# A change to a kernel

A Trainium2 kernel in raw Bass. Each change is traced through the code before it is run; then its result is given, and at the end why.

## The inputs

The reference program's inputs, by name, type and shape:

~~~text
x: float32 [64, 128, 512]
ctx_2048: float32 [64, 128, 512]
L0_attn_Wq: float32 [512, 512]
L0_attn_bq: float32 [512]
L0_attn_Wk: float32 [512, 512]
L0_attn_bk: float32 [512]
L0_attn_Wv: float32 [512, 512]
L0_attn_bv: float32 [512]
L0_attn_Wo: float32 [512, 512]
L0_attn_bo: float32 [512]
L0_xattn_Wi: float32 [1536, 16]
L0_xattn_bi: float32 [16]
L0_xattn_Wf: float32 [1536, 16]
L0_xattn_bf: float32 [16]
L0_xattn_ln_scale: float32 [512]
L0_ffn_select_weight: float32 [8, 512, 8]
L0_ffn_select_mean_diff: float32 [8, 512]
L0_ffn_imp_center: float32 [8]
L0_ffn_imp_slope: float32 [8]
L0_ffn_lora_update: float32 [8, 512, 8]
L0_ffn_lora_degen: float32 [8, 512, 8]
L0_ffn_bias_w: float32 [8, 512]
L0_ffn_debias_w: float32 [8, 512]
~~~

## The kernel

This version passes the check below. Parts that the changes do not touch are left out, as marked.

~~~python
from collections import namedtuple
from contextlib import ExitStack
import concourse.bass as bass
from concourse import mybir
ALU = mybir.AluOpType
ACT = mybir.ActivationFunctionType
AX_X = mybir.AxisListType.X
F32 = mybir.dt.float32
F32R = mybir.dt.float32r
BF16 = mybir.dt.bfloat16
P = 128
NT = 64
E = 512
CH = E // P
H = 16
D = E // H
# ... lines 17 to 22 stand in the diff
NL = NX * NR + NX
LN_EPS = 1e-5
ML_EPS = 1e-6
LAGS = 6
PADS = 7
PEEL = 10
class Tile:
    def __init__(self, k, regs=None, dma=None, u=None):
        self.k, self.regs, self.dma, self.u = k, regs, dma, u
    def older(self, n):
        return Tile(self.k - n, self.regs, self.dma, self.u)
    def parity(self):
        return self.k % 2
    def real(self):
        return self.regs is not None or 0 <= self.k < NT
    def index(self):
        return self.k if self.u is None else self.u * 2 + self.k
def upto(tile, back=0):
    if tile.regs is None:
        return min(max(tile.k + 1 - back, 0), NT)
    return tile.regs[tile.k + 1 - back]
def upto_quarter(tile, j):
    if tile.regs is None:
        return 4 * tile.k + j + 1
    return tile.regs[("quarter", 4 * tile.k + j + 1)]
def landed(tile, pieces):
    if tile.dma is None:
        return 16 * pieces * (tile.k // 2 + 1)
    return tile.dma[(pieces, tile.k // 2 + 1)]
def stored(tile):
    return 16 * tile.k if tile.dma is None else tile.dma[("out", tile.k)]
def bass_decoder(nc, x, ctx, wq, wk, wv, wo, bqkv, bo, rope, ident, mask_l, mask_r, head_rows,
                 w_gate, b_gate, ln_scale, w_expert, debias, degen, expert_rows, out):
    with ExitStack() as stack:
        def sb(name, shape, dt=F32):
            return stack.enter_context(nc.sbuf_tensor(name, shape, dt))
        def sem(name):
            return stack.enter_context(nc.semaphore(name))
        w_high = [sb(f"w{n}_high", [P, CH, E], F32R) for n in "qkvo"]
        w_low = [sb(f"w{n}_low", [P, CH, E], F32R) for n in "qkvo"]
        bias3 = sb("bias3", [P, 3 * E], BF16)
        bias_mid = sb("bias_mid", [1, 3 * E], BF16)
        ones_bf = sb("ones_bf", [P, P], BF16)
# ... lines 66 to 77 stand in the diff
        wx_prod = sb("wx_prod", [P, CH, NW])
        wx_shift = sb("wx_shift", [P, NW])
        degen_sb = sb("degen_sb", [NL, E])
        xrow_sb = sb("xrow_sb", [P, 3, NX])
        half_neg = sb("half_neg", [P, H])
        zeros = sb("zeros", [H, P])
        xb = [sb(f"xb{i}", [P, E]) for i in range(2)]
        xr = [sb(f"xr{i}", [P, E]) for i in range(2)]
        x_high = sb("x_high", [P, CH, P], F32R)
        x_low = sb("x_low", [P, CH, P], F32R)
        QT = sb("QT", [P, E])
        KT = sb("KT", [P, E])
        VT = sb("VT", [P, E])
        VG = sb("VG", [P, CH, P])
# ... lines 92 to 99 left out
        st1 = sb("st1", [P, 6])
        mv1 = sb("mv1", [P, 2])
        ve1 = sb("ve1", [P, 1])
# ... lines 103 to 126 stand in the diff
        h_nn = sb("h_nn", [P, H])
        sq = sb("sq", [P, H, D])
        h_var = sb("h_var", [P, H])
        h_ve = sb("h_ve", [P, H])
        h_rs = sb("h_rs", [P, H])
        r2 = sb("r2", [P, E])
# ... lines 133 to 161 left out
        ve3 = sb("ve3", [P, 1])
        rs3 = sb("rs3", [P, 1])
        yo = sb("yo", [P, E])
# ... lines 165 to 176 stand in the diff
            gate_sb gmax_sb gkey_sb gkmax_sb oh_sb L_sb LT_ps LT_sb Y_ps y3_sb st3_sb mv3_sb
            ve3_sb rs3_sb yo_sb""".split()
        four = "Dx_sb Dm_sb C_sb".split()
        two = "x_in c_in r_in mb_in".split()
# ... lines 181 to 184 left out
        w_in = [[Dx[0][:, i].rearrange("p c n -> p (c n)") for i in range(CH)],
                [Dx[1][:, i].rearrange("p c n -> p (c n)") for i in range(CH)],
                [Mb[0][:, 4 * c:4 * c + 4, :].rearrange("p g n -> p (g n)") for c in range(CH)],
                [Mb[1][:, 4 * c:4 * c + 4, :].rearrange("p g n -> p (g n)") for c in range(CH)]]
        bias_in = [t[0:1, :] for t in (y3[0], y3[1], yo)]
# ... lines 190 to 196 stand in the diff
        ]
        CONST_IN = 16 * len(consts)
        def flat(t):
            return t[:].rearrange("p w v n -> p (w v n)")
        def chunks(t):
            return t[:].rearrange("p c n -> p (c n)")
        def edge(eng, t, *pairs):
            if t.regs is None:
                for semaphore, back in pairs:
                    eng.wait_ge(semaphore, upto(t, back))
        def steps(eng, step, stop=NT):
            for k in range(PEEL):
                step(Tile(k))
            with eng.Fori(PEEL // 2, stop // 2) as u:
                regs = {k: eng.snap(u * 2 + k) for k in range(-LAGS - 2, 3)}
                dma = {(n, k): eng.snap(u * (16 * n) + 16 * n * k) for n in (1, 4) for k in range(-1, 2)}
                dma |= {("out", k): eng.snap(u * 32 + 16 * k) for k in range(-LAGS, 2)}
                for k in range(2):
                    step(Tile(k, regs, dma, u))
            for k in range(stop, NT + LAGS):
                step(Tile(k))
        x_v = x.rearrange("b (u v w) e -> b w v u e", v=4, w=4)
# ... lines 219 to 224 stand in the diff
                for w in range(4):
                    rows = xb[t.parity()][32 * w:32 * w + 32, :]
                    sp.dma_start(rows, x_v[t.index(), w]).then_inc(
                        s.x_in[t.parity()], 16)
            def load_res(t):
                sp.dma_start(xr[t.parity()][:], x[t.index()]).then_inc(s.r_in[t.parity()], 16)
            def load_ctx(t):
                sp.dma_start(cb[t.parity()][:], ctx[t.index()]).then_inc(s.c_in[t.parity()], 16)
            def store(t):
                sp.wait_ge(s.yo_sb, upto(t))
                sp.dma_start(out[t.index()], yo[:]).then_inc(s.y_out, 16)
            def spread_M(t):
                sp.wait_ge(s.M_sb, upto(t))
                edge(sp, t, (s.Dx_sb[3], 2))
                sp.dma_start(m_dram[t.parity()], M_row[:]).then_inc(s.m_out, 16)
                sp.wait_ge(s.m_out, stored(t.older(-1)))
                sp.dma_start(Mb[t.parity()][:], m_dram[t.parity()].unsqueeze(0).broadcast_to([P, H, P])).then_inc(
# ... lines 242 to 244 left out
            load_ctx(Tile(0))
            for n, w in enumerate((wq, wk, wv, wo)):
                for c in range(CH):
                    sp.dma_start(w_in[n][c], w[c * P:(c + 1) * P]).then_inc(s.w_in, 16)
            load_x(Tile(1))
            def step(a):
                n2, n1, c, f = a.older(-2), a.older(-1), a.older(1), a.older(6)
                if n2.real():
# ... lines 253 to 266 stand in the diff
        def _(pe):
            mm = nc.tensor.matmul
            def transposes(dst, src):
                for c in range(CH):
                    last = nc.tensor.transpose(dst[:, c * P:(c + 1) * P], src[:, c * P:(c + 1) * P], id_sb[:])
# ... lines 272 to 285 stand in the diff
                    mm(bank[b][:], high[:, c, :], w_low[n][:, c, :], start=False, stop=False)
                for c in range(CH):
                    last = mm(bank[b][:], low[:, c, :], w_high[n][:, c, :], start=False, stop=c == CH - 1)
                return last
            def p_xT(t):
                pe.wait_ge(s.x_in[t.parity()], landed(t, 4))
                edge(pe, t, (s.cT_sb, 1), (s.r1_sb, 2), (s.x1T_sb, 2))
                transposes(bank[5], xb[t.parity()]).then_inc(s.xT_ps, 1)
            def p_q(t):
                if t.k == 0 and t.regs is None:
                    pe.wait_ge(s.low_set, 4)
                pe.wait_ge(s.xlow_sb, upto(t))
                edge(pe, t, (s.xhigh_sb, 0), (s.VT_sb, 1), (s.VG_sb, 1), (s.fn1_sb, 5))
                bias(4, 0)
# ... lines 300 to 315 stand in the diff
                transposes(bank[4], VT).then_inc(s.VG_ps, 1)
            def a_S(t):
                for j in range(4):
                    pe.wait_ge(s.C_sb[j], upto(t, 2))
                edge(pe, t, (s.QT_sb, 0), (s.KT_sb, 0), (s.Ohigh_sb, 1), (s.Olow_sb, 1))
                for w in range(4):
                    mm(quad[:, w, 0:P], pair_l[:], pair_r[:], start=True, stop=True, skip_group_check=True)
                for v in range(4):
                    for c in range(4):
                        cols = slice(v * P + 32 * c, v * P + 32 * c + 32)
                        for w in range(4):
                            rows = slice(32 * w, 32 * w + 32)
                            last = mm(quad[32 * c:32 * c + 32, w, 32 * v:32 * v + 32], QT[rows, cols], KT[rows, cols],
                                      start=False, stop=True, skip_group_check=True, tile_position=(32 * w, 32 * c))
                last.then_inc(s.S_ps, 1)
            def a_O(t):
                pe.wait_ge(s.pads_set, PADS)
                pe.wait_ge(s.PT_sb, upto(t))
                pe.wait_ge(s.VG_sb, upto(t))
                edge(pe, t, (s.sub_sb, 0), *[(s.C_sb[j], 2) for j in range(4)])
                for v in range(4):
                    for w in range(4):
                        for c in range(4):
                            rows = slice(32 * c, 32 * c + 32)
                            last = mm(quad[32 * w:32 * w + 32, c, 32 * v:32 * v + 32], VG[rows, v, 32 * w:32 * w + 32],
                                      PT[rows, w, v, :], start=True, stop=True, skip_group_check=True,
                                      tile_position=(32 * c, 32 * w))
                last.then_inc(s.O_ps, 1)
            def a_proj(t):
                pe.wait_ge(s.Olow_sb, upto(t))
                edge(pe, t, (s.Ohigh_sb, 0), (s.cT_sb, 0), (s.xlow_sb, -1), (s.x1T_sb, 1))
                high = O_high[:].rearrange("p (c n) -> p c n", n=P)
                low = O_low[:].rearrange("p (c n) -> p c n", n=P)
                product(5, high, low, 3, True).then_inc(s.proj_ps, 1)
            def m_cT(t):
# ... lines 351 to 381 stand in the diff
                edge(pe, t, (s.x1T_sb, 0), (s.cT_sb, 0), (s.sub_sb, -1), (s.Ohigh_sb, -1), (s.Olow_sb, -1))
                for n in range(CH):
                    for j in range(4):
                        rows = slice(32 * j, 32 * j + 32)
# ... lines 386 to 404 stand in the diff
                pe.wait_ge(s.QT_sb, upto(t, -4))
                edge(pe, t, (s.VT_sb, -3), (s.VG_sb, -3))
                for c in range(CH):
                    last = mm(bank[4][:, 0:NW], x2T[:, c, :], wx_sb[:, c, :], start=(c == 0), stop=(c == CH - 1))
                last.then_inc(s.F_ps, 1)
# ... lines 410 to 420 stand in the diff
            pe.wait_ge(s.pads_set, PADS)
            for c in range(CH):
                last = mm(bank[4][:, 0:NW], ones_f[:], wx_prod[:, c, :], start=(c == 0), stop=(c == CH - 1))
# ... lines 424 to 430 stand in the diff
                    m_gate(c)
# ... lines 432 to 449 stand in the diff
                    x_Y(g)
                if a.real():
                    p_xT(a)
# ... lines 453 to 472 left out
        def _(act):
            go = nc.scalar.activation
            def p_xT(t):
                act.wait_ge(s.xT_ps, upto(t))
                edge(act, t, (s.q_ps, 1), (s.k_ps, 1), (s.v_ps, 1))
                go(chunks(x_high), bank[5][:], ACT.Copy).then_inc(s.xhigh_sb, 1)
            def p_VG(t):
                act.wait_ge(s.VG_ps, upto(t))
                edge(act, t, (s.O_ps, 1))
                go(chunks(VG), bank[4][:], ACT.Copy).then_inc(s.VG_sb, 1)
            def a_exp(t):
                act.wait_ge(s.sub_sb, upto(t))
                edge(act, t, (s.sum_sb, 1), (s.PT_sb, 1))
                go(flat(ex), flat(ex), ACT.Exp).then_inc(s.ex_sb, 1)
            def a_O(t):
                act.wait_ge(s.O_ps, upto(t))
                edge(act, t, (s.proj_ps, 1))
                go(O_high[:].rearrange("p (g c n) -> p c g n", c=4, n=2),
# ... lines 491 to 510 stand in the diff
                act.wait_ge(s.gexp_sb, upto(t))
                edge(act, t, (s.logf_sb, 1))
# ... lines 513 to 526 stand in the diff
                              bias=a_col[t.parity()][:, h:h + 1], scale=-1.0)
                last.then_inc(s.Dx_sb[j], 1)
            def m_Hs(t):
# ... lines 530 to 542 stand in the diff
                go(chunks(x2T), bank[6][:], ACT.Copy).then_inc(s.x2T_sb, 1)
            def x_exp(t):
                act.wait_ge(s.fv_sb, upto(t))
                edge(act, t, (s.fe1_sb, 1))
                go(f_e[:], f_v[:], ACT.Exp, scale=-1.0).then_inc(s.fe_sb, 1)
            def x_LT(t):
                act.wait_ge(s.LT_ps, upto(t))
                edge(act, t, (s.Y_ps, 1))
                go(LT[:], bank[6][0:NL, 0:P], ACT.Copy).then_inc(s.LT_sb, 1)
# ... lines 552 to 555 left out
            for n in range(4):
                for c in range(CH):
                    last = go(w_high[n][:, c, :], w_in[n][c], ACT.Copy)
                last.then_inc(s.high_set, 1)
            act.wait_ge(s.low_set, 4)
            act.wait_ge(s.pads_set, PADS)
# ... lines 562 to 582 stand in the diff
                if e.real():
                    x_x2T(e)
                if c.real():
                    m_Dx(c, 3)
                if b.real():
                    m_x1T(b)
                    m_gs(b)
# ... lines 590 to 599 stand in the diff
            tt = nc.gpsimd.tensor_tensor
            def p_xres(t):
                pool.wait_ge(s.r_in[t.parity()], landed(t, 1))
                pool.wait_ge(s.r1_sb, upto(t, 2))
                tt(xr[t.parity()][:], xr[t.parity()][:], bo_sb[:], ALU.add).then_inc(s.xres_sb, 1)
            def a_scale(t):
                pool.wait_ge(s.rec_sb, upto(t))
                tt(ex[:], ex[:], w_rec[:].unsqueeze(3).broadcast_to([P, 4, 4, 32]), ALU.mult).then_inc(s.exn_sb, 1)
            def m_mask(t, j):
                pool.wait_ge(s.pads_set, PADS)
                pool.wait_ge(s.Dx_sb[j], upto(t))
# ... lines 611 to 616 stand in the diff
                tt(h_rs[:], h_ve[:], half_neg[:], ALU.pow).then_inc(s.hrs_sb, 1)
            def r_y2(t):
                pool.wait_ge(s.y1_sb, upto(t))
                tt(r2[:], r2[:], lns_sb[:], ALU.mult).then_inc(s.y2_sb, 1)
            def r_r2(t):
                pool.wait_ge(s.y2_sb, upto(t))
                edge(pool, t, (s.x1_sb, 0))
                tt(r2[:], r2[:], x1[t.parity()][:], ALU.add).then_inc(s.r2_sb, 1)
            def rsqrt(t, ve, rs, ve_sem, rs_sem, used):
                pool.wait_ge(ve_sem, upto(t))
                edge(pool, t, (used, 1))
# ... lines 628 to 635 stand in the diff
                last = tt(w_low[3][:, c, :], w_in[3][c], w_high[3][:, c, :], ALU.subtract)
            last.then_inc(s.low_set, 1)
            def step(a):
# ... lines 639 to 655 left out
                    r_pow(c)
                if f.real():
                    rsqrt(f, ve3, rs3, s.ve3_sb, s.rs3_sb, s.yo_sb)
# ... lines 659 to 664 stand in the diff
        def _(dve):
            tt = nc.vector.tensor_tensor
            ts = nc.vector.tensor_scalar
            stt = nc.vector.scalar_tensor_tensor
            red = nc.vector.tensor_reduce
            def turn(dst, b):
                return nc.vector.transpose(dst[:].rearrange("p (g h n) -> p h g n", h=H, n=2), bank[b][:])
            def p_QT(t):
                dve.wait_ge(s.q_ps, upto(t))
                edge(dve, t, (s.S_ps, 1))
                turn(QT, 4).then_inc(s.QT_sb, 1)
            def p_KT(t):
                dve.wait_ge(s.k_ps, upto(t))
                edge(dve, t, (s.S_ps, 1))
                turn(KT, 6).then_inc(s.KT_sb, 1)
            def p_VT(t):
                dve.wait_ge(s.v_ps, upto(t))
                edge(dve, t, (s.VG_ps, 1))
                turn(VT, 4).then_inc(s.VT_sb, 1)
            def p_low(t):
                dve.wait_ge(s.xhigh_sb, upto(t))
                edge(dve, t, (s.q_ps, 1), (s.k_ps, 1), (s.v_ps, 1))
                tt(chunks(x_low), bank[5][:], chunks(x_high), ALU.subtract).then_inc(s.xlow_sb, 1)
# ... lines 688 to 691 left out
            def a_sub(t):
                dve.wait_ge(s.max_sb, upto(t))
                edge(dve, t, (s.PT_sb, 1))
                tt(ex[:], scores, neg_max[:].unsqueeze(3).broadcast_to([P, 4, 4, 32]), ALU.add).then_inc(s.sub_sb, 1)
            def a_sum(t):
                dve.wait_ge(s.ex_sb, upto(t))
                red(w_sum[:], ex[:], AX_X, ALU.add).then_inc(s.sum_sb, 1)
# ... lines 699 to 706 left out
            def a_low(t):
                dve.wait_ge(s.Ohigh_sb, upto(t))
                edge(dve, t, (s.proj_ps, 1))
                tt(O_low[:].rearrange("p (g c n) -> p c g n", c=4, n=2),
                   quad[:, :, 0:P].rearrange("p c (g n) -> p c g n", n=2),
                   O_high[:].rearrange("p (g c n) -> p c g n", c=4, n=2), ALU.subtract).then_inc(s.Olow_sb, 1)
            def norm_stats(t, r, st, mv, ve, st_sem, mv_sem, ve_sem):
                edge(dve, t, (ve_sem, 1))
                nc.vector.bn_stats(st[:], r[:]).then_inc(st_sem, 1)
                dve.wait_ge(s.pads_set, PADS)
# ... lines 717 to 719 left out
                ts(ve[:], mv[:, 1:2], LN_EPS, None, ALU.add).then_inc(ve_sem, 1)
            def a_r1(t):
                dve.wait_ge(s.proj_ps, upto(t))
                dve.wait_ge(s.xres_sb, upto(t))
                tt(r1[:], bank[5][:], xr[t.parity()][:], ALU.add).then_inc(s.r1_sb, 1)
            def a_stats(t):
                dve.wait_ge(s.r1_sb, upto(t))
                edge(dve, t, (s.rs1_sb, 1))
                norm_stats(t, r1, st1, mv1, ve1, s.st1_sb, s.mv1_sb, s.ve1_sb)
            def a_x1(t):
                dve.wait_ge(s.rs1_sb, upto(t))
                edge(dve, t, (s.r2_sb, 2), (s.x1T_ps, 2))
                ts(x1[t.parity()][:], r1[:], mv1[:, 0:1], rs1[:], ALU.subtract, ALU.mult).then_inc(s.x1_sb, 1)
            def m_abs(t):
                dve.wait_ge(s.gs_sb, upto(t))
                edge(dve, t, (s.gexp_sb, 1))
                stt(out=g_abs[32:GW, :], in0=gs[32:GW, :], scalar=-1.0, in1=gs[32:GW, :], op0=ALU.mult,
                    op1=ALU.min).then_inc(s.gabs_sb, 1)
            def m_scan(t):
                dve.wait_ge(s.gln_sb, upto(t))
                stt(out=log_f[:], in0=gs[32:GW, :], scalar=0.0, in1=g_ln[32:GW, :], op0=ALU.min,
                    op1=ALU.subtract).then_inc(s.logf_sb, 1)
                dve.wait_ge(s.logf_sb, upto(t))
# ... lines 743 to 769 stand in the diff
                stt(out=h_nn[:], in0=h_n2[:], scalar=ML_EPS, in1=h_n2[:], op0=ALU.mult, op1=ALU.mult).then_inc(s.hnn_sb, 1)
            def r_var(t):
                dve.wait_ge(s.sq_sb, upto(t))
                red(h_var[:], sq[:], AX_X, ALU.add).then_inc(s.hvar_sb, 1)
                dve.wait_ge(s.hvar_sb, upto(t))
                dve.wait_ge(s.hnn_sb, upto(t))
                edge(dve, t, (s.hrs_sb, 1))
                stt(out=h_ve[:], in0=h_var[:], scalar=1.0 / D, in1=h_nn[:], op0=ALU.mult, op1=ALU.add).then_inc(s.hve_sb, 1)
# ... lines 778 to 785 stand in the diff
                norm_stats(t, r2, st2, mv2, ve2, s.st2_sb, s.mv2_sb, s.ve2_sb)
            def r_x2(t):
                dve.wait_ge(s.rs2_sb, upto(t))
                tt(rs2sq[:], rs2[:], rs2[:], ALU.mult).then_inc(s.rs2sq_sb, 1)
                dve.wait_ge(s.y3_sb, upto(t, 2))
                edge(dve, t, (s.x2T_ps, 2))
                ts(x2[t.parity()][:], r2[:], mv2[:, 0:1], rs2[:], ALU.subtract, ALU.mult)
                dve.wait_ge(s.rs2sq_sb, upto(t))
                ts(x2sq[t.parity()][:], mv2[:, 1:2], rs2sq[:], float(E), ALU.mult, ALU.mult).then_inc(s.x2_sb, 1)
            nw = NX * NR
            def x_shift(t):
                dve.wait_ge(s.F_ps, upto(t))
                edge(dve, t, (s.L_sb, 1), (s.fn2_sb, 1))
                tt(fz[:], bank[4][:, 0:2 * nw], wx_shift[:, 0:2 * nw], ALU.subtract).then_inc(s.fz_sb, 1)
                stt(out=f_n1[:], in0=bank[4][:, 2 * nw:NW], scalar=-2.0, in1=wx_shift[:, 2 * nw:NW],
                    op0=ALU.mult, op1=ALU.add).then_inc(s.fn1_sb, 1)
            def x_choose(t):
                dve.wait_ge(s.fz_sb, upto(t))
                tt(fz2[:], fz[:, 0:nw].rearrange("p (n r) -> p n r", r=NR),
                   fz[:, 0:nw].rearrange("p (n r) -> p n r", r=NR), ALU.mult).then_inc(s.fz2_sb, 1)
                dve.wait_ge(s.fn1_sb, upto(t))
                dve.wait_ge(s.x2_sb, upto(t))
                ts(f_n2[:], f_n1[:], x2sq[t.parity()][:], None, ALU.add).then_inc(s.fn2_sb, 1)
                dve.wait_ge(s.fz2_sb, upto(t))
                red(f_sc[:], fz2[:], AX_X, ALU.add)
# ... lines 811 to 813 left out
                tt(f_s[:], f_sc[:], f_n3[:], ALU.mult).then_inc(s.fs_sb, 1)
                dve.wait_ge(s.fs_sb, upto(t))
                tt(f_u[:], f_s[:], xrow_sb[:, 0, :], ALU.subtract).then_inc(s.fu_sb, 1)
                dve.wait_ge(s.fu_sb, upto(t))
                edge(dve, t, (s.fe_sb, 1))
                tt(f_v[:], f_u[:], xrow_sb[:, 1, :], ALU.mult).then_inc(s.fv_sb, 1)
            def x_gate(t):
                dve.wait_ge(s.fe_sb, upto(t))
                ts(f_e1[:], f_e[:], 1.0, None, ALU.add).then_inc(s.fe1_sb, 1)
# ... lines 823 to 827 left out
                stt(out=g_key[:], in0=gate[:], scalar=g_max[:], in1=xrow_sb[:, 2, :], op0=ALU.is_equal,
                    op1=ALU.mult).then_inc(s.gkey_sb, 1)
                edge(dve, t, (s.y3_sb, 2))
                ts(g_rest[t.parity()][:], g_max[:], -1.0, 2.0, ALU.mult, ALU.add)
# ... lines 832 to 835 left out
                ts(L[:, nw:NL], g_key[:], g_kmax[:], g_max[:], ALU.is_equal, ALU.mult).then_inc(s.oh_sb, 1)
                dve.wait_ge(s.oh_sb, upto(t))
                tt(L[:, 0:nw].rearrange("p (n r) -> p n r", r=NR),
                   fz[:, nw:2 * nw].rearrange("p (n r) -> p n r", r=NR),
                   L[:, nw:NL].unsqueeze(2).broadcast_to([P, NX, NR]), ALU.mult).then_inc(s.L_sb, 1)
            def x_y3(t):
# ... lines 842 to 844 left out
                stt(out=y3[t.parity()][:], in0=x2[t.parity()][:], scalar=g_rest[t.parity()][:], in1=bank[6][:],
                    op0=ALU.mult, op1=ALU.add).then_inc(s.y3_sb, 1)
            def x_stats(t):
                dve.wait_ge(s.y3_sb, upto(t))
                edge(dve, t, (s.rs3_sb, 1))
                norm_stats(t, y3[t.parity()], st3, mv3, ve3, s.st3_sb, s.mv3_sb, s.ve3_sb)
            def x_yo(t):
# ... lines 852 to 875 stand in the diff
            ts(bias_in[0], bias_in[0], float(D) ** -0.5, None, ALU.mult).then_inc(s.scale_set, 1)
            dve.wait_ge(s.scale_set, 1)
            for n in range(3):
# ... lines 879 to 881 left out
                tt(bias_rest[n], bias_in[n], bias3[0:1, cols], ALU.subtract).then_inc(s.bias_step, 1)
# ... lines 883 to 886 left out
                tt(bias3[64:65, cols], bias_rest[n], bias_mid[:, cols], ALU.subtract).then_inc(s.bias_step, 1)
            for c in range(CH):
                middle = wx_sb[:, c, 2 * nw:NW]
                tt(wx_prod[:, c, 0:nw].rearrange("p (n r) -> p n r", r=NR),
                   wx_sb[:, c, 0:nw].rearrange("p (n r) -> p n r", r=NR),
                   middle.unsqueeze(2).broadcast_to([P, NX, NR]), ALU.mult)
                last = tt(wx_prod[:, c, nw:2 * nw].rearrange("p (n r) -> p n r", r=NR),
                          wx_sb[:, c, nw:2 * nw].rearrange("p (n r) -> p n r", r=NR),
                          debias_sb[:, c, :].unsqueeze(2).broadcast_to([P, NX, NR]), ALU.mult)
            last.then_inc(s.prod_set, 1)
            tt(wx_prod[:, :, 2 * nw:NW], wx_sb[:, :, 2 * nw:NW], wx_sb[:, :, 2 * nw:NW],
               ALU.mult).then_inc(s.prod_set, 2)
            dve.wait_ge(s.shift_ps, 1)
            nc.vector.tensor_copy(wx_shift[:], bank[4][:, 0:NW]).then_inc(s.shift_set, 1)
            dve.wait_ge(s.shift_set, 1)
            for n in range(3):
                dve.wait_ge(s.high_set, n + 1)
                for c in range(CH):
                    last = tt(w_low[n][:, c, :], w_in[n][c], w_high[n][:, c, :], ALU.subtract)
                last.then_inc(s.low_set, 1)
# ... lines 907 to 959 left out
def kernel(**inputs):
# ... lines 961 to 965 left out
    pair = np.arange(E).reshape(H, D // 2, 2).transpose(0, 2, 1).reshape(E)
    token = np.arange(P) % 32 * 4 + np.arange(P) // 32
    inv = (1.0 / 10000.0 ** (np.arange(0, D, 2, dtype=np.float32) / np.float32(D))).astype(np.float32)
# ... lines 969 to 971 left out
    scale = D ** -0.5
    rope = np.stack([cos2 * scale, sin2 * scale, cos2, sin2], 1).astype(np.float32)
# ... lines 974 to 1016 left out
~~~

## The check

Each version is built for the chip and then run in the instruction-level simulator with its race detector on. The run must end, and the outputs must be finite and agree with the reference within bounds. A version can fail by a data race, a semaphore race, a deadlock, NaN or inf, wrong values, a read of memory that it has not written, or a refusal by the build. The simulator fills memory that was never written with NaN and refuses most reads of bytes that still belong to an earlier tile.

## Change 1, to the kernel above

~~~diff
--- before.py
+++ after.py
@@ -17,6 +17,8 @@
 HD = D + 1
 G = 16
 GW = 32 + H
+GM = 64 + H
+TW = P + 4
 NX = 8
 NR = 8
 NW = 2 * NX * NR + NX
@@ -66,12 +68,12 @@
         ones_f = sb("ones_f", [P, P])
         bo_sb = sb("bo_sb", [P, E])
         id_sb = sb("id_sb", [P, P])
-        center = sb("center", [P, P])
+        head_t = sb("head_t", [P, TW])
         pair_l = sb("pair_l", [33, P], BF16)
         pair_r = sb("pair_r", [33, P], BF16)
-        wg_sb = sb("wg_sb", [P, 3, CH, GW])
-        wg_ctx = sb("wg_ctx", [P, CH, GW])
-        bg_sb = sb("bg_sb", [GW, 1])
+        wg_sb = sb("wg_sb", [P, 3, CH, GM])
+        wg_ctx = sb("wg_ctx", [P, CH, GM])
+        bg_sb = sb("bg_sb", [GM, 1])
         lns_sb = sb("lns_sb", [P, E])
         wx_sb = sb("wx_sb", [P, CH, NW])
         debias_sb = sb("debias_sb", [P, CH, NX])
@@ -103,24 +105,23 @@
         rs1 = sb("rs1", [P, 1])
         x1 = [sb(f"x1_{i}", [P, E]) for i in range(2)]
         cb = [sb(f"cb{i}", [P, E]) for i in range(2)]
-        c1 = sb("c1", [P, H, HD])
+        c1 = [sb(f"c1_{i}", [P, H, D]) for i in range(2)]
         x1T = [sb(f"x1T{i}", [P, CH, P]) for i in range(2)]
         cT = [sb(f"cT{i}", [P, CH, P]) for i in range(2)]
-        gs = sb("gs", [GW, P])
+        gs = sb("gs", [GM, P])
         g_abs = sb("g_abs", [GW, P])
         g_exp = sb("g_exp", [GW, P])
         g_ln = sb("g_ln", [GW, P])
         log_f = sb("log_f", [H, P])
         Fs = sb("Fs", [H, P])
-        a_row = sb("a_row", [H, P])
         M_row = sb("M_row", [H, P])
-        FM = sb("FM", [H, P])
         Mb = [sb(f"Mb{i}", [P, H, P]) for i in range(2)]
-        a_col = [sb(f"a_col{i}", [P, H]) for i in range(2)]
+        a_col = [sb(f"a_col{i}", [P, GM]) for i in range(2)]
         eFM = [sb(f"eFM{i}", [P, H]) for i in range(2)]
         Dx = [sb(f"Dx{i}", [P, 4, CH, P]) for i in range(2)]
         m_dram = nc.dram_tensor("m_rows", (2, H, P), F32, kind="Internal").ap()
-        Hs = sb("Hs", [P, H, HD])
+        HT = sb("HT", [P, CH, P])
+        Hs = sb("Hs", [P, CH, TW])
         h_n0 = sb("h_n0", [P, H])
         h_n1 = sb("h_n1", [P, H])
         h_n2 = sb("h_n2", [P, H])
@@ -165,12 +166,12 @@
         quad = stack.enter_context(nc.psum_tensor("quad", [P, 4, 512], F32))
         bank = {i: stack.enter_context(nc.psum_tensor(f"bank{i}", [P, 512], F32)) for i in range(4, 8)}
         once = """const_in w_in bias_step prod_set shift_ps scale_set
-            shift_set pads_set high_set low_set center_set""".split()
+            shift_set pads_set high_set low_set center_set mean_set""".split()
         each = """xT_ps xhigh_sb xlow_sb q_ps k_ps v_ps QT_sb KT_sb VT_sb VG_ps VG_sb xres_sb
             S_ps max_sb sub_sb ex_sb sum_sb rec_sb exn_sb PT_sb
             O_ps Ohigh_sb Olow_sb proj_ps r1_sb st1_sb mv1_sb ve1_sb rs1_sb x1_sb
-            x1T_ps x1T_sb cT_ps cT_sb c1_ps c1_sb gate_ps gs_sb gabs_sb gexp_sb gln_sb logf_sb
-            Fs_sb a_sb M_sb FM_sb aT_ps acol_sb QK_ps H_ps Hs_sb sq_sb
+            x1T_ps x1T_sb cT_ps cT_sb c1_sb gate_ps gs_sb gabs_sb gexp_sb gln_sb logf_sb
+            Fs_sb a_sb M_sb FM_sb aT_ps acol_sb QK_ps HT_ps HT_sb H_ps Hs_sb sq_sb
             hn0_sb hn1_sb hn2_sb hnn_sb hvar_sb hve_sb hrs_sb y1_sb y2_sb r2_sb
             st2_sb mv2_sb ve2_sb rs2_sb x2_sb rs2sq_sb
             x2T_ps x2T_sb F_ps fz_sb fz2_sb fn1_sb fn2_sb fn3_sb fs_sb fu_sb fv_sb fe_sb fe1_sb
@@ -190,7 +191,7 @@
         bias_rest = [t[0:1, :] for t in (x1[0], x1[1], x2[0])]
         consts = [
             *[(bias_in[n], bqkv[:, n * E:(n + 1) * E]) for n in range(3)], (bo_sb[:], bo.broadcast_to([P, E])), (id_sb[:], ident),
-            (wg_sb[:], w_gate.rearrange("(m c p) n -> p m c n", p=P, c=CH)), (bg_sb[:], b_gate),
+            (wg_sb[:, :, :, 0:GW], w_gate.rearrange("(m c p) n -> p m c n", p=P, c=CH)), (bg_sb[0:GW], b_gate),
             (lns_sb[:], ln_scale.broadcast_to([P, E])), (wx_sb[:], w_expert.rearrange("(c p) n -> p c n", p=P)),
             (debias_sb[:], debias.rearrange("(c p) n -> p c n", p=P)), (degen_sb[:], degen),
             (xrow_sb[:], expert_rows.unsqueeze(0).broadcast_to([P, 3, NX])),
@@ -219,6 +220,7 @@
         block = stack.enter_context(nc.Block())
         @block.sync
         def _(sp):
+            sp.wait_ge(s.center_set, 1)
             for dst, src in consts:
                 sp.dma_start(dst, src).then_inc(s.const_in, 16)
             def load_x(t):
@@ -253,14 +255,15 @@
                     sp.wait_ge(s.xT_ps, upto(n2, 2))
                     load_x(n2)
                 if n1.real():
-                    sp.wait_ge(s.cT_ps, upto(n1, 2))
-                    load_ctx(n1)
                     sp.wait_ge(s.r1_sb, upto(n1, 2))
                     load_res(n1)
                 if f.real():
                     store(f)
                 if c.real():
                     spread_M(c)
+                if n1.real():
+                    sp.wait_ge(s.c1_sb, upto(n1, 2))
+                    load_ctx(n1)
             steps(sp, step, NT - 2)
             sp.wait_ge(s.y_out, 16 * NT)
         @block.tensor
@@ -272,14 +275,6 @@
                 return last
             def bias(b, n):
                 mm(bank[b][:], ones_bf[:], bias3[:, n * E:(n + 1) * E], start=True, stop=False)
-            def high_part(b, high, n, lo, hi):
-                for c in range(lo, hi):
-                    mm(bank[b][:], high[:, c, :], w_high[n][:, c, :], start=False, stop=False)
-                    mm(bank[b][:], high[:, c, :], w_low[n][:, c, :], start=False, stop=False)
-            def low_part(b, low, n):
-                for c in range(CH):
-                    last = mm(bank[b][:], low[:, c, :], w_high[n][:, c, :], start=False, stop=c == CH - 1)
-                return last
             def product(b, high, low, n, first):
                 for c in range(CH):
                     mm(bank[b][:], high[:, c, :], w_high[n][:, c, :], start=first and c == 0, stop=False)
@@ -300,16 +295,14 @@
                 product(4, x_high, x_low, 0, False).then_inc(s.q_ps, 1)
             def p_k(t):
                 pe.wait_ge(s.x2T_sb, upto(t, 4))
-                edge(pe, t, (s.xhigh_sb, 0), (s.xlow_sb, 0), (s.Hs_sb, 3), (s.acol_sb, 2), (s.y3_sb, 6), (s.LT_sb, 6))
+                edge(pe, t, (s.xhigh_sb, 0), (s.xlow_sb, 0), (s.Hs_sb, 3), (s.y3_sb, 6), (s.LT_sb, 6))
                 bias(6, 1)
                 product(6, x_high, x_low, 1, False).then_inc(s.k_ps, 1)
             def p_v(t):
-                edge(pe, t, (s.xhigh_sb, 0), (s.xlow_sb, 0), (s.VG_sb, 1), (s.QT_sb, 0), (s.fn1_sb, 4))
+                pe.wait_ge(s.fn1_sb, upto(t, 4))
+                edge(pe, t, (s.xhigh_sb, 0), (s.xlow_sb, 0), (s.VG_sb, 1), (s.QT_sb, 0))
                 bias(4, 2)
-                high_part(4, x_high, 2, 0, 2)
-            def p_v_rest(t):
-                high_part(4, x_high, 2, 2, CH)
-                low_part(4, x_low, 2).then_inc(s.v_ps, 1)
+                product(4, x_high, x_low, 2, False).then_inc(s.v_ps, 1)
             def p_VG(t):
                 pe.wait_ge(s.VT_sb, upto(t))
                 edge(pe, t, (s.QT_sb, 0), (s.fn1_sb, 4))
@@ -351,31 +344,24 @@
                 pe.wait_ge(s.c_in[t.parity()], landed(t, 1))
                 edge(pe, t, (s.xlow_sb, 0), (s.r1_sb, 1), (s.x1T_sb, 1))
                 transposes(bank[5], cb[t.parity()]).then_inc(s.cT_ps, 1)
-            def m_c1(t):
-                edge(pe, t, (s.cT_sb, 0), (s.gs_sb, 0), (s.Hs_sb, 1))
-                for c in range(CH):
-                    last = mm(bank[7][:, c * P:(c + 1) * P], cT[t.parity()][:, c, :], center[:], start=True, stop=True)
-                last.then_inc(s.c1_ps, 1)
             def m_x1T(t):
                 pe.wait_ge(s.x1_sb, upto(t))
                 edge(pe, t, (s.cT_sb, 0), (s.xlow_sb, -1), (s.r1_sb, 0))
                 transposes(bank[5], x1[t.parity()]).then_inc(s.x1T_ps, 1)
             def m_gate(t):
                 pe.wait_ge(s.x1T_sb, upto(t))
-                edge(pe, t, (s.cT_sb, 0), (s.c1_sb, 1), (s.Hs_sb, 2))
+                edge(pe, t, (s.cT_sb, 0), (s.acol_sb, 1), (s.Hs_sb, 2))
                 for n in range(CH):
-                    mm(bank[7][0:GW, 0:P], wg_sb[:, 0, n, :], x1T[t.parity()][:, n, :], start=(n == 0), stop=False)
+                    mm(bank[7][0:GM, 0:P], wg_sb[:, 0, n, :], x1T[t.parity()][:, n, :], start=(n == 0), stop=False)
                 for n in range(CH):
-                    last = mm(bank[7][0:GW, 0:P], wg_ctx[:, n, :], cT[t.parity()][:, n, :], start=False,
+                    last = mm(bank[7][0:GM, 0:P], wg_ctx[:, n, :], cT[t.parity()][:, n, :], start=False,
                               stop=(n == CH - 1))
                 last.then_inc(s.gate_ps, 1)
             def m_aT(t):
-                pe.wait_ge(s.pads_set, PADS)
                 pe.wait_ge(s.FM_sb, upto(t))
                 pe.wait_ge(s.Hs_sb, upto(t, 1))
-                edge(pe, t, (s.y3_sb, 5), (s.x2T_sb, 3), (s.KT_sb, -1), (s.LT_sb, 4))
-                nc.tensor.transpose(bank[6][:, 0:H], a_row[:], id_sb[0:H, 0:H])
-                nc.tensor.transpose(bank[6][:, H:2 * H], FM[:], id_sb[0:H, 0:H]).then_inc(s.aT_ps, 1)
+                edge(pe, t, (s.gs_sb, 0), (s.a_sb, 0), (s.HT_sb, 1))
+                nc.tensor.transpose(bank[7][:, 0:GM], gs[:], id_sb[0:GM, 0:GM]).then_inc(s.aT_ps, 1)
             def m_QK(t):
                 for j in range(3):
                     pe.wait_ge(s.Dm_sb[j], upto(t))
@@ -386,19 +372,29 @@
                         last = mm(quad[:, j, n * P:(n + 1) * P], cT[t.parity()][rows, n, :], x1T[t.parity()][rows, n, :],
                                   start=True, stop=True)
                 last.then_inc(s.QK_ps, 1)
-            def m_H(t):
-                pe.wait_ge(s.LT_sb, upto(t, 3))
+            def m_HT(t):
+                pe.wait_ge(s.c1_sb, upto(t))
                 for j in range(4):
                     pe.wait_ge(s.C_sb[j], upto(t))
-                edge(pe, t, (s.c1_sb, 0), (s.acol_sb, 0), (s.y3_sb, 4), (s.x2T_sb, 2), (s.KT_sb, -2), (s.gs_sb, -1))
-            def heads(t, lo, hi):
-                for h in range(lo, hi):
-                    last = mm(bank[6 + h // 8][:, (h % 8) * HD:(h % 8 + 1) * HD], Dx[t.parity()][:, h % 4, h // 4, :],
-                              c1[:, h, :], start=True, stop=True)
-                return last
+                pe.wait_ge(s.gs_sb, upto(t, -1))
+                edge(pe, t, (s.Hs_sb, 1), (s.acol_sb, 0))
+                for n in range(CH):
+                    for j in range(4):
+                        last = mm(bank[7][32 * j:32 * j + 32, n * P:(n + 1) * P], c1[t.parity()][:, 4 * n + j, :],
+                                  Dx[t.parity()][:, j, n, :], start=True, stop=True, skip_group_check=True,
+                                  tile_position=(0, 32 * j))
+                last.then_inc(s.HT_ps, 1)
+            def m_H(t):
+                pe.wait_ge(s.HT_sb, upto(t))
+                pe.wait_ge(s.LT_sb, upto(t, 3))
+                edge(pe, t, (s.y3_sb, 4), (s.x2T_sb, 2), (s.KT_sb, -2))
+                for n in range(CH):
+                    last = mm(bank[6 + n // 2][:, (n % 2) * TW:(n % 2 + 1) * TW], HT[:, n, :], head_t[:],
+                              start=True, stop=True)
+                last.then_inc(s.H_ps, 1)
             def x_x2T(t):
                 pe.wait_ge(s.x2_sb, upto(t))
-                edge(pe, t, (s.Hs_sb, -1), (s.acol_sb, -2), (s.y3_sb, 2), (s.KT_sb, -3), (s.LT_sb, 2))
+                edge(pe, t, (s.Hs_sb, -1), (s.y3_sb, 2), (s.KT_sb, -3), (s.LT_sb, 2))
                 transposes(bank[6], x2[t.parity()]).then_inc(s.x2T_ps, 1)
             def x_F(t):
                 pe.wait_ge(s.x2T_sb, upto(t))
@@ -410,11 +406,11 @@
             def x_LT(t):
                 pe.wait_ge(s.L_sb, upto(t))
                 pe.wait_ge(s.KT_sb, upto(t, -5))
-                edge(pe, t, (s.Hs_sb, -2), (s.acol_sb, -3), (s.y3_sb, 1), (s.x2T_sb, -1))
+                edge(pe, t, (s.Hs_sb, -2), (s.y3_sb, 1), (s.x2T_sb, -1))
                 nc.tensor.transpose(bank[6][0:NL, 0:P], L[:], id_sb[:]).then_inc(s.LT_ps, 1)
             def x_Y(t):
-                pe.wait_ge(s.acol_sb, upto(t, -4))
-                edge(pe, t, (s.LT_sb, 0), (s.Hs_sb, -3), (s.x2T_sb, -1), (s.KT_sb, -5))
+                pe.wait_ge(s.Hs_sb, upto(t, -3))
+                edge(pe, t, (s.LT_sb, 0), (s.x2T_sb, -1), (s.KT_sb, -5))
                 mm(bank[6][:], LT[:], degen_sb[:], start=True, stop=True).then_inc(s.Y_ps, 1)
             pe.wait_ge(s.const_in, CONST_IN)
             pe.wait_ge(s.prod_set, 3)
@@ -424,7 +420,8 @@
             last.then_inc(s.shift_ps, 1)
             pe.wait_ge(s.shift_set, 1)
             pe.wait_ge(s.bias_step, 15)
-            pe.wait_ge(s.center_set, 11)
+            pe.wait_ge(s.center_set, 12)
+            pe.wait_ge(s.mean_set, 6)
             def step(a):
                 b, c, d, e, f, g = [a.older(n) for n in range(1, 7)]
                 if c.real():
@@ -432,18 +429,15 @@
                 if b.real():
                     a_S(b)
                 if d.real():
-                    m_H(d)
-                    heads(d, 0, 5)
+                    m_HT(d)
                 if b.real():
                     p_v(b)
                 if d.real():
-                    heads(d, 5, H).then_inc(s.H_ps, 1)
-                if b.real():
-                    p_v_rest(b)
+                    m_H(d)
+                if b.real():
                     m_cT(b)
                 if c.real():
                     m_aT(c)
-                    m_c1(c)
                 if b.real():
                     p_VG(b)
                 if g.real():
@@ -491,20 +485,20 @@
                    quad[:, :, 0:P].rearrange("p c (g n) -> p c g n", n=2), ACT.Copy).then_inc(s.Ohigh_sb, 1)
             def m_cT(t):
                 act.wait_ge(s.cT_ps, upto(t))
-                edge(act, t, (s.c1_ps, 2), (s.gate_ps, 2), (s.QK_ps, 2))
+                edge(act, t, (s.gate_ps, 2), (s.QK_ps, 2))
                 go(chunks(cT[t.parity()]), bank[5][:], ACT.Copy).then_inc(s.cT_sb, 1)
-            def m_c1(t):
-                act.wait_ge(s.c1_ps, upto(t))
+            def m_HT(t):
+                act.wait_ge(s.HT_ps, upto(t))
                 edge(act, t, (s.H_ps, 1))
-                go(c1[:, :, 0:D], bank[7][:].rearrange("p (h d) -> p h d", d=D), ACT.Copy).then_inc(s.c1_sb, 1)
+                go(chunks(HT), bank[7][:], ACT.Copy).then_inc(s.HT_sb, 1)
             def m_x1T(t):
                 act.wait_ge(s.x1T_ps, upto(t))
                 edge(act, t, (s.gate_ps, 2), (s.QK_ps, 2))
                 go(chunks(x1T[t.parity()]), bank[5][:], ACT.Copy).then_inc(s.x1T_sb, 1)
             def m_gs(t):
                 act.wait_ge(s.gate_ps, upto(t))
-                edge(act, t, (s.gabs_sb, 1), (s.logf_sb, 1), (s.a_sb, 1))
-                go(gs[:], bank[7][0:GW, 0:P], ACT.Identity, bias=bg_sb[:]).then_inc(s.gs_sb, 1)
+                edge(act, t, (s.aT_ps, 1))
+                go(gs[:], bank[7][0:GM, 0:P], ACT.Identity, bias=bg_sb[:]).then_inc(s.gs_sb, 1)
             def m_softplus(t):
                 act.wait_ge(s.gabs_sb, upto(t))
                 go(g_exp[32:GW, :], g_abs[32:GW, :], ACT.Exp).then_inc(s.gexp_sb, 1)
@@ -513,14 +507,14 @@
                 go(g_ln[32:GW, :], g_exp[32:GW, :], ACT.Ln, bias=1.0).then_inc(s.gln_sb, 1)
             def m_acol(t):
                 act.wait_ge(s.aT_ps, upto(t))
-                edge(act, t, (s.hn0_sb, 2))
-                go(a_col[t.parity()][:], bank[6][:, 0:H], ACT.Copy)
-                go(eFM[t.parity()][:], bank[6][:, H:2 * H], ACT.Exp, scale=-1.0).then_inc(s.acol_sb, 1)
+                edge(act, t, (s.hn0_sb, 2), (s.c1_sb, 2))
+                go(a_col[t.parity()][:], bank[7][:, 0:GM], ACT.Copy)
+                go(eFM[t.parity()][:], bank[7][:, 32:32 + H], ACT.Exp, scale=-1.0).then_inc(s.acol_sb, 1)
             def m_Dx(t, j):
                 if j == 2:
                     act.wait_ge(s.mb_in[t.parity()], landed(t, 1))
                     act.wait_ge(s.acol_sb, upto(t))
-                    act.wait_ge(s.H_ps, upto(t, 2))
+                    act.wait_ge(s.HT_ps, upto(t, 2))
                 for n in range(CH):
                     h = 4 * n + j
                     last = go(Dx[t.parity()][:, j, n, :], Mb[t.parity()][:, h, :], ACT.Exp,
@@ -530,13 +524,13 @@
                 act.wait_ge(s.H_ps, upto(t))
                 edge(act, t, (s.hn1_sb, 1), (s.y1_sb, 1))
                 for m in range(2):
-                    last = go(Hs[:, 8 * m:8 * m + 8, :], bank[6 + m][:, 0:8 * HD].rearrange("p (h d) -> p h d", d=HD),
+                    last = go(Hs[:, 2 * m:2 * m + 2, :], bank[6 + m][:, 0:2 * TW].rearrange("p (c n) -> p c n", n=TW),
                               ACT.Copy)
                 last.then_inc(s.Hs_sb, 1)
             def r_sq(t):
                 act.wait_ge(s.Hs_sb, upto(t))
                 edge(act, t, (s.hvar_sb, 1))
-                go(sq[:], Hs[:, :, 0:D], ACT.Square).then_inc(s.sq_sb, 1)
+                go(sq[:].rearrange("p (c j) d -> p c (j d)", j=4), Hs[:, :, 0:P], ACT.Square).then_inc(s.sq_sb, 1)
             def x_x2T(t):
                 act.wait_ge(s.x2T_ps, upto(t))
                 edge(act, t, (s.F_ps, 1))
@@ -562,21 +556,22 @@
             def step(a):
                 b, c, d, e, f = [a.older(n) for n in range(1, 6)]
                 if d.real():
+                    m_Hs(d)
+                if b.real():
+                    m_cT(b)
+                if d.real():
                     r_sq(d)
                 if f.real():
                     x_exp(f)
                 if b.real():
-                    m_cT(b)
+                    p_VG(b)
                 if c.real():
                     m_acol(c)
-                if b.real():
-                    p_VG(b)
                 if a.real():
                     p_xT(a)
                 if b.real():
                     a_O(b)
                 if c.real():
-                    m_c1(c)
                     m_Dx(c, 2)
                     m_Dx(c, 0)
                     m_Dx(c, 1)
@@ -590,10 +585,10 @@
                     m_softplus(b)
                 if f.real():
                     x_LT(f)
+                if c.real():
+                    m_HT(c)
                 if a.real():
                     a_exp(a)
-                if c.real():
-                    m_Hs(c)
             steps(act, step)
         @block.gpsimd
         def _(pool):
@@ -611,6 +606,13 @@
                 nc.gpsimd.affine_select(Dx[t.parity()][:, j], Dx[t.parity()][:, j], compare_op=ALU.is_ge, fill=0.0, base=0,
                                         pattern=[[0, CH], [1, P]],
                                         channel_multiplier=-1).then_inc(s.Dm_sb[j], 1)
+            def m_c1(t):
+                pool.wait_ge(s.acol_sb, upto(t))
+                pool.wait_ge(s.c_in[t.parity()], landed(t, 1))
+                pool.wait_ge(s.HT_ps, upto(t, 2))
+                tt(c1[t.parity()][:, :, 0:D - 1], cb[t.parity()][:].rearrange("p (h d) -> p h d", d=D)[:, :, 0:D - 1],
+                   a_col[t.parity()][:, 64:GM].unsqueeze(2).broadcast_to([P, H, D - 1]),
+                   ALU.subtract).then_inc(s.c1_sb, 1)
             def r_pow(t):
                 pool.wait_ge(s.hve_sb, upto(t))
                 edge(pool, t, (s.y1_sb, 1))
@@ -628,8 +630,17 @@
                 tt(rs[:], ve[:], half_neg[:, 0:1], ALU.pow).then_inc(rs_sem, 1)
             pool.wait_ge(s.const_in, CONST_IN)
             nc.gpsimd.memset(half_neg[:], -0.5).then_inc(s.pads_set, 1)
-            nc.gpsimd.memset(c1[:], 1.0).then_inc(s.pads_set, 1)
-            tt(wg_ctx[:], wg_sb[:, 1], wg_sb[:, 2], ALU.add).then_inc(s.pads_set, 1)
+            for i in range(2):
+                last = nc.gpsimd.memset(c1[i][:], 1.0)
+            last.then_inc(s.pads_set, 1)
+            nc.gpsimd.memset(wg_sb[:, 0, :, GW:GM], 0.0).then_inc(s.mean_set, 1)
+            nc.gpsimd.memset(wg_ctx[:, :, GW:GM], 0.0).then_inc(s.mean_set, 1)
+            for j in range(4):
+                pool.wait_ge(s.mean_set, 2 + j)
+                place = wg_ctx[32 * j:32 * j + 32].rearrange("p c n -> p (c n)")[:, 64 + j:CH * GM:GM + 4]
+                nc.gpsimd.memset(place, 1.0 / D).then_inc(s.mean_set, 1)
+            pool.wait_ge(s.mean_set, 6)
+            tt(wg_ctx[:, :, 0:GW], wg_sb[:, 1, :, 0:GW], wg_sb[:, 2, :, 0:GW], ALU.add).then_inc(s.pads_set, 1)
             pool.wait_ge(s.pads_set, PADS)
             pool.wait_ge(s.high_set, 4)
             for c in range(CH):
@@ -659,6 +670,7 @@
                 if c.real():
                     r_y2(c)
                 if b.real():
+                    m_c1(b)
                     m_mask(b, 2)
             steps(pool, step)
         @block.vector
@@ -743,27 +755,28 @@
                 nc.vector.tensor_tensor_scan(Fs[:], log_f[:], zeros[:], 0.0, ALU.add,
                                              ALU.add).then_inc(s.Fs_sb, 1)
                 dve.wait_ge(s.Fs_sb, upto(t))
-                edge(dve, t, (s.aT_ps, 1))
-                tt(a_row[:], gs[0:H, :], Fs[:], ALU.subtract).then_inc(s.a_sb, 1)
+                tt(gs[0:H, :], gs[0:H, :], Fs[:], ALU.subtract).then_inc(s.a_sb, 1)
                 dve.wait_ge(s.a_sb, upto(t))
                 if t.regs is not None or t.k >= 1:
                     dve.wait_ge(s.m_out, stored(t))
-                nc.vector.tensor_tensor_scan(M_row[:], a_row[:], a_row[:], -3.0e38, ALU.max,
+                nc.vector.tensor_tensor_scan(M_row[:], gs[0:H, :], gs[0:H, :], -3.0e38, ALU.max,
                                              ALU.max).then_inc(s.M_sb, 1)
                 dve.wait_ge(s.M_sb, upto(t))
-                tt(FM[:], Fs[:], M_row[:], ALU.add).then_inc(s.FM_sb, 1)
+                tt(gs[32:GW, :], Fs[:], M_row[:], ALU.add).then_inc(s.FM_sb, 1)
             def m_C(t, j):
                 dve.wait_ge(s.QK_ps, upto(t))
                 dve.wait_ge(s.Dm_sb[j], upto(t))
                 stt(out=Dx[t.parity()][:, j], in0=quad[:, j, :].rearrange("p (c n) -> p c n", n=P),
                     scalar=float(D) ** -0.5, in1=Dx[t.parity()][:, j], op0=ALU.mult, op1=ALU.mult).then_inc(s.C_sb[j], 1)
+            def quads(t):
+                return t[:].rearrange("p (c j) -> p c j", j=4)
             def r_norm(t):
                 dve.wait_ge(s.Hs_sb, upto(t))
                 dve.wait_ge(s.acol_sb, upto(t))
-                stt(out=h_n0[:], in0=Hs[:, :, D], scalar=-1.0, in1=eFM[t.parity()][:], op0=ALU.mult,
+                stt(out=quads(h_n0), in0=Hs[:, :, P:TW], scalar=-1.0, in1=quads(eFM[t.parity()]), op0=ALU.mult,
                     op1=ALU.max).then_inc(s.hn0_sb, 1)
                 dve.wait_ge(s.hn0_sb, upto(t))
-                tt(h_n1[:], Hs[:, :, D], h_n0[:], ALU.max).then_inc(s.hn1_sb, 1)
+                tt(quads(h_n1), Hs[:, :, P:TW], quads(h_n0), ALU.max).then_inc(s.hn1_sb, 1)
                 dve.wait_ge(s.hn1_sb, upto(t))
                 ts(h_n2[:], h_n1[:], ML_EPS, 1e18, ALU.add, ALU.min).then_inc(s.hn2_sb, 1)
                 dve.wait_ge(s.hn2_sb, upto(t))
@@ -778,8 +791,9 @@
             def r_y(t):
                 dve.wait_ge(s.hrs_sb, upto(t))
                 dve.wait_ge(s.x2_sb, upto(t, 1))
-                tt(r2[:].rearrange("p (h d) -> p h d", d=D), Hs[:, :, 0:D],
-                   h_rs[:].unsqueeze(2).broadcast_to([P, H, D]), ALU.mult).then_inc(s.y1_sb, 1)
+                tt(r2[:].rearrange("p (c j d) -> p c j d", j=4, d=D),
+                   Hs[:, :, 0:P].rearrange("p c (j d) -> p c j d", d=D),
+                   quads(h_rs).unsqueeze(3).broadcast_to([P, CH, 4, D]), ALU.mult).then_inc(s.y1_sb, 1)
             def r_stats(t):
                 dve.wait_ge(s.r2_sb, upto(t))
                 edge(dve, t, (s.rs2_sb, 1))
@@ -852,24 +866,27 @@
                 dve.wait_ge(s.rs3_sb, upto(t))
                 dve.wait_ge(s.y_out, stored(t))
                 ts(yo[:], y3[t.parity()][:], mv3[:, 0:1], rs3[:], ALU.subtract, ALU.mult).then_inc(s.yo_sb, 1)
+            nc.vector.memset(bg_sb[:], 0.0).then_inc(s.center_set, 1)
             nc.vector.memset(bias3[:], 0.0)
             nc.vector.memset(zeros[:], 0.0).then_inc(s.pads_set, 1)
             nc.vector.memset(ones_f[:], 1.0).then_inc(s.pads_set, 1)
             nc.vector.memset(ones_bf[:], 1.0).then_inc(s.pads_set, 1)
             nc.vector.memset(pair_l[:], 0.0).then_inc(s.center_set, 1)
             nc.vector.memset(pair_r[:], 0.0).then_inc(s.center_set, 1)
-            nc.vector.memset(center[:], 0.0).then_inc(s.center_set, 1)
-            dve.wait_ge(s.center_set, 3)
+            nc.vector.memset(head_t[:], 0.0).then_inc(s.center_set, 1)
+            dve.wait_ge(s.center_set, 4)
             for n in range(2):
                 row = slice(32 * n, 32 * n + 1)
                 nc.vector.memset(pair_l[row, :].rearrange("p (g n) -> p g n", n=2)[:, :, n], 1.0).then_inc(s.center_set, 1)
                 last = nc.vector.memset(pair_r[row, :].rearrange("p (g n) -> p g n", n=2)[:, :, 1 - n], -1e30)
                 last.then_inc(s.center_set, 1)
             for i in range(4):
-                nc.vector.memset(center[32 * i:32 * i + 32, 32 * i:32 * i + 32], -1.0 / D).then_inc(s.center_set, 1)
+                column = 32 * i + D - 1
+                nc.vector.memset(head_t[32 * i:32 * i + 32, column:column + 1], -1.0).then_inc(s.center_set, 1)
             dve.wait_ge(s.const_in, CONST_IN)
-            dve.wait_ge(s.center_set, 11)
-            tt(center[:], center[:], id_sb[:], ALU.add).then_inc(s.pads_set, 1)
+            dve.wait_ge(s.center_set, 12)
+            nc.vector.tensor_copy(head_t[:, P:TW], id_sb[:, D - 1:P:D])
+            tt(head_t[:, 0:P], head_t[:, 0:P], id_sb[:], ALU.add).then_inc(s.pads_set, 1)
             dve.wait_ge(s.w_in, 16 * 4 * CH)
             for c in range(CH):
                 ts(w_in[0][c], w_in[0][c], float(D) ** -0.5, None, ALU.mult)
~~~

### Trace

1. The hunks, in order.
   - Constants: `GM`=80, `TW`=132.
   - Buffers: `center` becomes `head_t` [P,132]; `wg_sb`, `wg_ctx`, `bg_sb` and `gs` widen to 80; `c1` becomes two [P,16,32] buffers; `a_col` becomes [P,80]; `HT` is new; `Hs` is [P,4,132]; `a_row` and `FM` go.
   - Semaphores: `mean_set`, `HT_ps`, `HT_sb` added, `c1_ps` removed.
   - SP: first wait on `center_set`; `load_ctx` moves behind `spread_M` and waits `c1_sb`.
   - PE: `p_v` whole, `m_c1` gone, `m_aT` moves to bank 7, `m_HT` (bank 7) and a new `m_H` (banks 6, 7) replace `heads`; edges change.
   - ACT: `m_HT`, new step order. Pool: `m_c1`, setup of means. DVE: in-place `gs`, new `Hs` views, `head_t` setup.

2. Set-up counts. `pads_set`: Pool gives half_neg, c1 and the wg_ctx add; DVE gives zeros, ones_f, ones_bf and head_t: 7 = `PADS`. `center_set`: bg, pair_l, pair_r, head_t make 4; the rows loop adds 4, the column loop 4: 12. `mean_set`: 2 memsets plus 4 places: 6. SP's `wait_ge(s.center_set, 1)` is met by the first DVE increment, the bg memset, so the bias DMA into `bg_sb[0:GW]` follows it. Each counter has one incrementing engine.

3. Are all 80 gate columns written before PE reads them? `wg_sb[:, 0, :, GW:GM]` is zeroed, 0:GW arrives by DMA, and planes 1 and 2 are read only in 0:GW. `wg_ctx` 48:80 is zeroed, then places are set at index 64+j+84c: for j=3, c=3 that is 319, inside 320, and it equals 80c + 64 + 4c + j, head 4c+j. PE waits `mean_set` 6 and `pads_set` 7. Rows 64 to 79 of `gs` are head means with bias 0, and rows 48 to 63 are zero. No byte is unwritten.

4. Algebra. `c1` columns 0..30 are ctx minus mean and column 31 keeps 1.0 from the memset. `m_HT` puts head 4n+j at partitions 32j, columns 128n, with `Dx[:, j, n]`, the slice in which `m_Dx` wrote head 4n+j. Row 32j+31 is therefore the normaliser. `head_t` column 32i+31 is -1 over rows 32i..32i+31, plus identity: row 31 gives 0, so the column is minus the sum of the other 31 centred channels, which is centred channel 31. Columns 128..131 copy id columns 31, 63, 95, 127: the normalisers. `quads` maps h=4c+j alike for `eFM`, `h_n0` and `h_rs`. Values agree.

5. Operands. `m_HT`: stationary [128,32], moving [128,128], output quadrant j matches `tile_position=(0, 32 * j)`. Every matmul is a lone `start=True`, so cleared bits cost nothing. `m_H` uses 264 fp32 columns per bank, under 512. The transpose of `gs` [80,128] with id[0:80,0:80] gives [128,80]. DVE's `tt(gs[32:GW], Fs, M_row)` has both inputs in quadrant 0. Pool's `m_c1` reads SBUF only. The 4-D views have three free dims after the partition.

6. Bank 7, middle trip, PE step s. `m_gate(s-2)` waits `x1T_sb(s-2)`, which ACT produced in step s-1 after `m_acol(s-3)`, so the previous reader of the transpose is done; ACT is strict FIFO as the Trainium skill's PSUM page states. `m_HT(s-3)` waits `gs_sb` with back -1, i.e. gs(s-2). `m_H(s-3)` waits `HT_sb(s-3)`. `m_aT(s-2)` waits `Hs_sb(s-3)`. Each writer follows the last reader by a wait that is not inside `edge`.

7. Bank 6, where acol waits were dropped. `m_aT` no longer writes it. `x_Y(s-6)` waits Hs(s-3), ACT's first act of step s, behind x_LT(s-6) and x_x2T(s-5) of step s-1. `p_k(s)` waits x2T(s-4); its x2 waited `y3_sb` back 2, y3(s-6). `x_LT` keeps its KT wait. The order holds.

8. Bank 4. `p_v(t)` now waits fn1(t-4) explicitly. Could that hang? The old code needed that same event before the same write, and no fn1 line waits on v(t). DVE's step order is left out, but the diff does not change it. QT(t) before `p_v(t)` in steady state follows from `x_F(t-4)` waiting `QT_sb` back -4.

9. In-place `gs`. `m_gs(t)` in the loop waits only `gate_ps(t)`; PE issued `m_aT(t-1)` a step earlier, and matmuls complete in program order by the Trainium skill's TensorE page, so the transpose has read the old tile. DVE's own chain logf, Fs, a, M, FM waits at each link, so FM overwrites rows 32..47 after the `m_scan` read of them.

10. New double buffers. `c1[t%2]`: Pool waits `HT_ps(t-2)`. `Dx` likewise: ACT waits `HT_ps(t-2)` at j=2, and j=0, 1, 3 follow. `HT`: rewritten after HT_ps(t), itself behind H(t-1) on PE. `a_col[t%2]`: acol(t) waits aT_ps(t), behind m_HT(t-1), which waited c1(t-1). Is Pool order across cores enough for c1(t-2)? `m_HT(t-2)` itself waited `c1_sb(t-2)`, so yes.

11. `cb` reuse. `load_ctx(n1)` waits c1(n1-2), the Pool read. The PE read by `m_cT` has lost its own wait; c1 follows acol, aT, and `m_cT` of that tile one PE step before, so it is covered.

12. Does SP's new wait close a cycle? In SP step a, ctx(a+1) waits c1(a-1). That needs aT(a-1) in PE step a+1, whose ctx is ctx(a), sent in SP step a-1. M(a-1) is spread, res(a+1) and x(a+2) are sent, all before the wait. Trip 0 waits for 0. Pool's step heading is left out; c1 stands before `m_mask(b, 2)` of the same tile.

13. ACT: does `m_HT(a-2)` before `a_exp(a)` hang? HT_ps(a-2) needs gate(a-1), S(a), C(a-2), c1(a-2) and gs(a-1). gs(a-1) and all Dx(a-2) precede it on ACT. S(a) already waits C(a-2), so `a_exp(a)` already depended on the masks; c1(a-2) lies before mask 2 on Pool. HT_ps needs no exp(a). `m_Hs(d)` opens the next step, after `m_HT`. `p_VG(b)` ahead of `m_acol(c)` needs aT(c) on PE, which needs Hs(d), already issued. No cycle appears.

14. Last trip: `m_HT(63)` waits gs min(65,64)=64, reachable. Loop register keys stay within -8..2. Space grows 1984+16+1536+512+2048+512-1024 = 5584 B; the total cannot be formed from the printed lines.

15. Weighing. No fault was followed to failure. The riskiest new access is the bank 7 chain gate, HT, H, aT; `pe.wait_ge(s.gs_sb, upto(t, -1))`, `pe.wait_ge(s.HT_sb, upto(t))` and `pe.wait_ge(s.Hs_sb, upto(t, 1))` close it. The residual risk is a hang or space problem in the unprinted step orders and buffers. The forecast is a pass.

Verdict before the run: it passes the check (chance of passing: 82 in 100).

### Result

The version failed with a data race.

~~~text
PsumBankConflict: PSUM bank conflict (core 0): PE WRITE(bank5) and the earlier Activation READ(bank5) both use PSUM bank 5, partitions 0-31, and nothing orders them: the earlier instruction is Activation instruction #291 and engine PE is only synchronized with Activation instructions through #290.
Prior Instruction I-5177 : ACT Activation wait:S[cT_ps]>=R[Activation_tmp_5169] out=[dt.float32@cT1_set:[[512, 128], [1, 512]]] in=[dt.float32@bank5_set:[[512, 128], [1, 512]], 0, 1, 0] func=ActivationFunctionType.Copy  update:S[cT_sb]++1
Current Instruction I-3566 :  PE Matmult wait:S[x_in0]>=R[PE_tmp_3563] out=[dt.float32@bank5_set:[[512, 128], [1, 128]]] in=[dt.float32@id_sb_set:[[128, 128], [1, 128]], dt.float32@xb0_set:[[512, 128], [1, 128]]] start_tensor_calc=True stop_tensor_calc=True is_transpose=True tile_size=(128, 128) tile_position=(0, 0) 
~~~

## Trying a fix

PE in `p_xT` writes bank 5, through the `xb0` transpose that waits `x_in0`, while Activation #291, the Copy of bank 5 into `cT1` by `m_cT`, may still read it. PE knows Activation only through #290. In loop step a, PE issues `m_cT(b)`, later `x_Y(g)`, then `p_xT(a)`. The edge `(s.cT_sb, 1)` waits only in peeled trips. Formerly `x_Y(g)` waited `acol_sb` for tile a-2, and ACT ran `m_acol(c)` after `m_cT(b)`, which ordered the read. The change made it `pe.wait_ge(s.Hs_sb, upto(t, -3))`, tile a-3, and ACT now runs `m_Hs(d)` before `m_cT(b)`. Step 7 checked that replacement for bank 6 only. `p_xT` can itself wait `cT_sb` of tile a-1. Waiting there names the actual reader, and `acol_sb` need not return to bank 6's chain.

~~~diff
--- before.py
+++ after.py
@@ -285,5 +285,6 @@
             def p_xT(t):
                 pe.wait_ge(s.x_in[t.parity()], landed(t, 4))
-                edge(pe, t, (s.cT_sb, 1), (s.r1_sb, 2), (s.x1T_sb, 2))
+                pe.wait_ge(s.cT_sb, upto(t, 1))
+                edge(pe, t, (s.r1_sb, 2), (s.x1T_sb, 2))
                 transposes(bank[5], xb[t.parity()]).then_inc(s.xT_ps, 1)
             def p_q(t):
~~~

The transpose of tile a now starts only after ACT has copied `cT` of tile a-1, in the loop as in the peeled trips. No cycle appears: PE has issued `m_H(d)` and `m_cT(b)` before this wait, and ACT reaches the copy after only `m_Hs(d)`. Key 0 exists among the loop registers, and no buffer or increment is added. The remaining risk is another order lost with the `acol_sb` wait, in step orders that are not printed. Chance of passing: 86 in 100.

The patched version passed the check.

The run confirms that waiting for the copy of the previous tile is enough for the check; the patched version was not run on a chip. The patch cures the fault and adds no order that the kernel before the change lacked, since its `acol_sb` wait already covered that copy. It gives up no part of the change. Restoring that wait in `x_Y` would be another place to mend, but one that orders bank 5 only indirectly.

## Why change 1 failed

A wait on a later compute instruction of an in-order engine also covers that engine's earlier compute instructions; the Trainium skill's PSUM page calls the ScalarE queue strict FIFO. Before the change, a wait meant for bank 6 thus protected bank 5 as well, while `edge`, which acts only `if t.regs is None`, gave nothing in the loop. The same page says that an overlapping TensorE write and ScalarE read raise `PSUM_COLLISION` and corrupt the read, so a chip is exposed when the timing overlaps.

The trace in hindsight. Step 7 went wrong by scope. It treats "where acol waits were dropped" as a matter of bank 6, and it even records that `x_Y` now waits on "ACT's first act of step s". It did not ask what else the acol wait protected. Step 1 had filed this plain `wait_ge` under "edges change".

No step visited the write of bank 5 by `p_xT`, which no hunk edits on PE. The printed code shows the gap: after PE's `m_cT(b)` the plain waits are `FM_sb` and `Hs_sb` in `m_aT`, `VT_sb` in `p_VG`, `Hs_sb` in `x_Y`, and `x_in` in `p_xT`. None of them covers Activation's copy for `m_cT(b)`.

Steps 13 and 15 weighed the new Activation order for hangs and the bank 7 chain. The sum of 5584 B in step 14 is right. Step 2's "Each counter has one incrementing engine" is false of `pads_set`, which its own count gives to Pool and DVE; this did no harm, because the printed waits on it ask for all 7.

To carry over. When a change swaps one plain wait for another, or reorders the queue that feeds it, list every bank and buffer whose last read or write was covered by that engine's earlier instructions, including those whose own waits sit in `edge` and so disappear in the loop.
